# Row gathers of the sparse attention tiles: completion tracking moved from two per-parity semaphores to four rotating lanes with one gather in flight on each

A Trainium2 kernel in raw Bass, reviewed for correctness before it was run.

## The reference

~~~python
import numpy as np
import jax
import jax.numpy as jnp
def _softmax(x, axis=-1):
    return jax.nn.softmax(x, axis=axis)
def _gelu(x):
    return jax.nn.gelu(x, approximate=True)
def _silu(x):
    return jax.nn.silu(x)
def _sigmoid(x):
    return jax.nn.sigmoid(x)
def _layernorm(x, axis=-1, eps=1e-5):
    m = jnp.mean(x, axis=axis, keepdims=True)
    v = jnp.var(x, axis=axis, keepdims=True)
    return (x - m) / jnp.sqrt(v + eps)
def _scatter_add(tgt, idx, src, axis=0):
    return tgt.at[idx].add(src)
def _segment_sum(src, seg, n):
    return jax.ops.segment_sum(src, seg, n)
kernel_name = 'mk_adj_preln_d1_adj_256_b18c82'
def setup_inputs(seed: int = 0):
    np.random.seed(seed)
    _w = jnp.asarray
    def _rec_inputs():
        import jax
        import jax.numpy as jnp
        _gk = jax.random.key(seed)
        x = -0.000929 + 1 * jax.random.normal(jax.random.fold_in(_gk, 1), (8192, 256), jnp.float32)
        _w = (1.0 + jnp.arange(8192, dtype=jnp.float32)) ** -0.5
        _w = _w / _w.mean()
        _pij = jnp.clip(0.00195312 * _w[:, None] * _w[None, :], 0.0, 1.0)
        _a = jax.random.uniform(jax.random.fold_in(_gk, 2), (8192, 8192)) < _pij
        _a = jnp.logical_or(_a, jnp.eye(8192, dtype=bool))
        _af = _a.astype(jnp.float32)
        _af = _af * jax.random.uniform(jax.random.fold_in(_gk, 3), (8192, 8192), jnp.float32, 0.05, 1)
        adj = _af
        return x, adj
    x, adj = _rec_inputs()
    def _L0_gnn_setup():
        import jax, jax.numpy as jnp
        import numpy as np
        N = 4096
        IN = 256
        H = 8
        D = 32
        ALPHA = 0.2
        key = jax.random.key(seed)
        ks = jax.random.split(key, 9)
        xav = lambda k, sh: jax.random.normal(k, sh, jnp.float32) * np.float32(np.sqrt(2.0 / (sh[0] + sh[-1])))
        return {'x': jax.random.normal(ks[0], (N, IN), jnp.float32), 'adj_matrix': jax.random.uniform(ks[1], (N, N), jnp.float32), 'W': xav(ks[2], (H * D, IN)), 'We': xav(ks[3], (H, 1)), 'be': jnp.zeros((H,), jnp.float32), 'a_src': xav(ks[4], (H, D)), 'a_dst': xav(ks[5], (H, D)), 'Wr': xav(ks[6], (H * D, IN)), 'br': jnp.zeros((H * D,), jnp.float32)}
    _L0_gnn_all = _L0_gnn_setup()
    _L0_gnn_in = {k: v for k, v in _L0_gnn_all.items() if k in ('W', 'We', 'be', 'a_src', 'a_dst', 'Wr', 'br', )}
    del _L0_gnn_all
    return {
        "x": x,
        "adj": adj,
        "L0_gnn_W": _L0_gnn_in["W"],
        "L0_gnn_We": _L0_gnn_in["We"],
        "L0_gnn_be": _L0_gnn_in["be"],
        "L0_gnn_a_src": _L0_gnn_in["a_src"],
        "L0_gnn_a_dst": _L0_gnn_in["a_dst"],
        "L0_gnn_Wr": _L0_gnn_in["Wr"],
        "L0_gnn_br": _L0_gnn_in["br"],
    }
def reference(x, adj, L0_gnn_W, L0_gnn_We, L0_gnn_be, L0_gnn_a_src, L0_gnn_a_dst, L0_gnn_Wr, L0_gnn_br):
    import jax
    import jax.numpy as jnp
    def _L0_gnn_ref(x, adj_matrix, W, We, be, a_src, a_dst, Wr, br):
        import jax, jax.numpy as jnp
        import numpy as np
        N = 4096
        IN = 256
        H = 8
        D = 32
        ALPHA = 0.2
        n = x.shape[0]
        h = (x @ W.T).reshape(n, H, D)
        s_src = jnp.einsum('nhd,hd->nh', h, a_src)
        s_dst = jnp.einsum('nhd,hd->nh', h, a_dst)
        attn = s_src[:, None, :] + s_dst[None, :, :]
        attn = attn + adj_matrix[:, :, None] * We[:, 0] + be
        mask = (adj_matrix > 0)[:, :, None]
        attn = jnp.where(mask, attn, -jnp.inf)
        attn = jax.nn.leaky_relu(attn, ALPHA)
        attn = jax.nn.softmax(attn, axis=1)
        h_out = jnp.einsum('ijh,jhd->ihd', attn, h).reshape(n, H * D)
        return h_out + x @ Wr.T + br
    h = jnp.maximum(_layernorm(x, axis=-1), 0.0)
    x = x + _L0_gnn_ref(h, adj, L0_gnn_W, L0_gnn_We, L0_gnn_be, L0_gnn_a_src, L0_gnn_a_dst, L0_gnn_Wr, L0_gnn_br)
    return x
_drawn_inputs = setup_inputs
def setup_inputs(seed=0):
    import zlib
    import numpy as np
    out = dict(_drawn_inputs(seed))
    spreads = {'L0_gnn_be': (0.0, 2.0), 'L0_gnn_br': (0.0, 0.1)}
    factors = {'L0_gnn_We': 2.95, 'L0_gnn_a_src': 2.996}
    for name, (base, spread) in spreads.items():
        noise = np.random.default_rng([zlib.crc32(name.encode()), seed]).standard_normal(out[name].shape)
        drawn = base * np.exp(spread * noise) if base else spread * noise
        out[name] = jnp.asarray(drawn.astype(out[name].dtype))
    for name, factor in factors.items():
        out[name] = (out[name] * factor).astype(out[name].dtype)
    return out
~~~

## The kernel before

This version passed the check below.

Parts that the change does not touch are left out, as marked.

~~~python
from contextlib import ExitStack
import numpy as np
import concourse.bass as bass
from concourse import mybir
ALU = mybir.AluOpType
ACT = mybir.ActivationFunctionType
F32 = mybir.dt.float32
U32 = mybir.dt.uint32
I32 = mybir.dt.int32
AX_X = mybir.AxisListType.X
P = 128
N = 8192
IN = 256
H = 8
D = 32
HD = H * D
TILES = N // P
UNITS = TILES // 2
ROW = HD + H
ALPHA = 0.2
EPS = 1e-5
NEG = -1e30
PAD = 64
JBITS = 17
LOW = (1 << JBITS) - 1
GSLOTS = 94
PIECES = 8
PIECE = N // PIECES
FIRST = 1
PHASES = [(1, 2, 75, 45, 2.2), (2, 3, 61, 30, 1.8), (3, 4, 58, 22, 1.8), (4, 5, 50, 22, 1.8), (5, 6, 44, 22, 1.8),
          (6, 7, 42, 22, 1.8), (7, 8, 40, 22, 1.8), (8, 14, 36, 18, 1.6), (14, 20, 29, 14, 1.8),
          (20, 32, 25, 14, 1.8), (32, 54, 23, 9, 1.8), (54, 60, 22, 9, 1.8), (60, 64, 18, 9, 1.8)]
PHASES = [(t, t + 1, K, segs, power) for t0, t1, K, segs, power in PHASES for t in range(t0, t1)]
KMAX = 8 * (max(p[2] for p in PHASES) // 8 + 1)
VMAX = 8 * max(p[3] for p in PHASES)
DVE_PRE_END = 20
GROUP = 8
HALF = N // 2
class Phase:
    def __init__(self, spec, landed):
        self.t0, self.t1, self.K, self.segs, self.power = spec
        self.n = self.t1 - self.t0
        self.c0 = self.t0 - FIRST
        self.rounds = self.K // 8 + 1
        self.act_slots = 10 if self.K < 20 or self.K > 38 else 14 if self.K < 32 else 16
        self.dve_pre = self.t0 < DVE_PRE_END
        self.parts = 2 if self.K < 30 else 3 if self.K < 40 else 8
        self.landed = landed
        self.loop = self.n > 1
    def dve_parts(self):
        n = self.K - self.act_slots
        cuts = [n * i // self.parts for i in range(self.parts + 1)]
        return list(zip(cuts[:-1], cuts[1:]))
    def slots(self, b, lo, hi):
        if self.loop:
            return [(lo, self.half[b] + lo, hi - lo)]
        at, n = (self.start + lo) % GSLOTS, hi - lo
        first = min(n, GSLOTS - at)
        return [(lo, at, first)] + ([(lo + first, 0, n - first)] if n > first else [])
    def slot(self, b, k):
        return self.slots(b, k, k + 1)[0][1]
def plan():
    landed, phases, at, owner, half = [0, 0], [], 0, [None] * GSLOTS, None
    part_sums = 0
    for spec in PHASES:
        ph = Phase(spec, list(landed))
        assert ph.n == 1 or ph.n >= 4 and ph.n % 2 == 0
        ph.parts_before = sum(q.n * q.parts for q in phases)
        ph.act_before = sum(q.n * q.act_slots for q in phases)
        if ph.loop:
            if half is None:
                first = ph.c0 % 2
                half = [0, GSLOTS // 2] if first == 0 else [GSLOTS // 2, 0]
                for c in (ph.c0, ph.c0 + 1):
                    assert all(o is None or o[2] < c for o in owner[half[c % 2]:half[c % 2] + GSLOTS // 2 - (c == ph.c0)])
            assert ph.K <= GSLOTS // 2
            ph.half = half
        else:
            assert half is None
            ph.start = at
            ph.free_at = [owner[ph.slot(0, k)] for k in range(ph.K)]
            for n, (lo, hi) in enumerate(ph.dve_parts()):
                for k in range(lo, hi):
                    owner[ph.slot(0, k)] = ("part_sum", part_sums + n + 1, ph.c0 + 1)
            for k in range(ph.K - ph.act_slots, ph.K):
                owner[ph.slot(0, k)] = ("tile_sum", ph.c0 + 1, ph.c0 + 1)
            part_sums += ph.parts
            at = (at + ph.K) % GSLOTS
        for c in range(ph.c0, ph.c0 + ph.n):
            landed[c % 2] += 16 * ph.K
        phases.append(ph)
    return phases
def segments(n, power):
    bounds = [0]
    for s in range(1, n + 1):
        bounds.append(max(bounds[-1] + 8, int(round(N * (s / n) ** power))))
    return bounds
def gat_kernel(nc, x, adj, W, We, be, a_src, a_dst, Wr, br, out):
    table = nc.dram_tensor("table", (N + PAD, ROW), F32, kind="Internal").ap()
    resid = nc.dram_tensor("resid", (N, HD), F32, kind="Internal").ap()
    dst_rows = nc.dram_tensor("dst_rows", (H, N), F32, kind="Internal").ap()
    with ExitStack() as ctx:
        phases = plan()
        def sb(name, shape, dt=F32):
            return ctx.enter_context(nc.sbuf_tensor(name, shape, dt))
        def sem(name):
            return ctx.enter_context(nc.semaphore(name))
        banks = ctx.enter_context(nc.psum_tensor("banks", [P, 8, 512], F32))
        ps_hnT = banks[:, 0:2, :].rearrange("p u (b n) -> p u b n", b=2)
        ps_hd = banks[:, 2:6, 0:ROW + H].rearrange("p (u b) n -> p u b n", u=2)
        ps_dst = banks[:, 2:6, 384:512].rearrange("p (u b) n -> p u b n", u=2)
        ps_res = banks[:, 6:8, :].rearrange("p u (b n) -> p u b n", b=2)
        ps_w, ps_w2 = banks[:, 6, :], banks[:, 7, :]
        ps_sum = banks[:, 0:2, 0:HD]
        ps_pt = [banks[:, q, :] for q in (2, 3, 6, 7)]
        ps_acc = banks[0:D, 4:6, 0:P]
        ps_out = banks[:, 4:6, 256:256 + D]
        ps_flag, ps_flag_row = banks[:, 6, :], banks[:, 7, :]
        ident = sb("ident", [P, P])
        ones = sb("ones", [P, P])
# ... lines 121 to 124 left out
        we_all = sb("we_all", [P, H])
        seg_base = {(n, w): sb(f"seg_base{n}", [P, n * 8]) for n, w in sorted({(ph.segs, ph.power) for ph in phases})}
        s_all = sb("s_all", [P, TILES, H])
        flags = sb("flags", [P, TILES])
# ... lines 129 to 131 left out
        adj_sb = sb("adj_sb", [P, 2, N])
        gath = sb("gath", [P, GSLOTS, ROW])
        work = sb("work", [P, max(5 * VMAX + 4 * KMAX, 2 * TILES * D)])
        val8, idx8, jpad, key_lo, key_hi = (work[:, i * VMAX:(i + 1) * VMAX] for i in range(5))
# ... lines 136 to 150 left out
        gflat = gath[:, :, :].rearrange("p k r -> p (k r)")
        at = [0]
        def part(width):
            at[0] += width
            return gflat[:, at[0] - width:at[0]]
        w_sb = part(2 * IN).rearrange("p (q n) -> p q n", q=2)
        wr_sb = part(2 * IN).rearrange("p (q n) -> p q n", q=2)
# ... lines 158 to 162 left out
        rt_sb = part(2 * 2 * HD).rearrange("p (u b n) -> p u b n", u=2, b=2)
        dst_sb = part(2 * 2 * P).rearrange("p (u b n) -> p u b n", u=2, b=2)
        stat = part(4 * 12).rearrange("p (u b n) -> p u b n", u=4, b=2)
        mv = part(4 * 4).rearrange("p (u b n) -> p u b n", u=4, b=2)
        rstd = part(4 * 2).rearrange("p (u b) -> p u b", u=4)
        sdev = part(4 * 2).rearrange("p (u b) -> p u b", u=4)
        assert at[0] <= GSLOTS * ROW
        bias_m = gflat[:, 0:N]
        dst_bc = gflat[:, N:2 * N]
        u_sb = [adj_sb[:, 1, :], gflat[:, 2 * N:3 * N]]
        a_t = adj_sb[:, 0, :]
        pt_sb = [pre[:, 0, 0:512], pre[:, 1, 0:512], w_all[:, 0, 0:512], w_all[:, 1, 0:512]]
        h_sb = [work[:, 0:TILES * D], work[:, TILES * D:2 * TILES * D]]
        ot_sb = sb("ot_sb", [D, 2, P])
        umax = sb("umax", [P, 2])
        ushift = sb("ushift", [P, 2])
        uleak = sb("uleak", [P, 2])
        nmax = sb("nmax", [P, 2])
        uden2 = sb("uden2", [P, 2, 2])
        uden = sb("uden", [P, 2])
        urec = sb("urec", [P, 2])
        dres = prob[:, 0:HD]
        dout = prob[:, HD:2 * HD]
        S = {n: sem(n) for n in (
            "ones_set", "held", "ident_set", "blk_zero", "blk_in", "w_in", "small_in", "wt_done", "wt_copied",
            "x_in0", "x_in1", "x_in2", "x_in3", "x_free", "bn_done", "mv_done", "sd_done", "eps_set", "rstd_done", "hn_done", "hnT_ps", "hnT_done",
            "proj_done", "hd_copied", "dst_copied", "s_done", "res_done", "br_added",
            "hd_out0", "hd_out1", "res_out0", "res_out1", "dst_out0", "dst_out1", "gath_zero", "pad_out", "base_set",
            "adj_in0", "adj_in1", "maxed", "scanned", "jadd", "jshift", "keyed", "masked_keys", "sorted_",
            "dec1", "dec2", "decoded", "az1", "az2", "pre_done", "flag_a", "flag_b",
            "gath_in0", "gath_in1", "z1", "z2", "z3", "z_ready", "exped", "summed_p", "recip", "normed",
            "weighted", "part_sum", "tile_sum", "out_copied", "out_st0", "out_st1", "res_in0", "res_in1",
            "fl_t", "fl_max", "fl_row", "fl_ready", "gr_ready", "act_weighted", "flag_init",
            "d_adj", "d_free", "d_mask", "d_ot", "d_oT", "d_dst0", "d_dst1", "d_w", "d_h0", "d_h1", "d_acc", "d_u1", "d_m1", "d_m2", "d_m", "d_leak", "d_own", "d_src", "d_exp",
            "d_tr", "d_ev", "d_used", "d_pv", "d_sum", "d_rec", "d_fin", "d_res", "d_out")}
        def hold(eng, semaphore, value):
            eng.wait_ge(semaphore, value)
            eng.sem_inc(S["held"], 1)
        def flagged_tiles(eng, body):
            with eng.Fori(0, TILES // GROUP) as gr:
                some = eng.value_load(group_row[0:1, bass.ds(gr, 1)], min_val=0, max_val=1)
                with eng.If(some > 0):
                    with eng.Fori(0, GROUP) as r:
                        t = gr * GROUP + r
                        flag = eng.value_load(flag_row[0:1, bass.ds(t, 1)], min_val=0, max_val=1)
                        with eng.If(flag > 0):
                            body(eng, t)
        def prepare(eng, e, ph, c, t, b):
            K = ph.K
            pv = pre[:, b, 0:K * H].rearrange("p (k h) -> p k h", h=H)
            e.tensor_tensor(pv, aval[:, b, 0:K].bitcast(F32).unsqueeze(2).to_broadcast([P, K, H]),
                            we_all[:, :].unsqueeze(1).to_broadcast([P, K, H]), ALU.mult).then_inc(S["az1"], 1)
            eng.wait_ge(S["az1"], c + 1)
            e.tensor_tensor(pv, pv, s_all[:, bass.ds(t, 1), :].to_broadcast([P, K, H]), ALU.add
                            ).then_inc(S["az2"], 1)
            eng.wait_ge(S["az2"], c + 1)
            e.tensor_tensor(pv, pv, off_mask[:, b, 0:K].unsqueeze(2).to_broadcast([P, K, H]), ALU.add
                            ).then_inc(S["pre_done"], 1)
        load_adj = lambda t: adj[bass.ts(t, P), :]
        by_unit = lambda a, u: a[bass.ts(u, 2 * P), :].rearrange("(b p) n -> p b n", p=P)
        block = ctx.enter_context(nc.Block())
        @block.sync
        def _(sp):
# ... lines 226 to 237 left out
            with sp.Fori(0, UNITS // 4) as i:
                for q in range(4):
                    u = 4 * i + q
                    sp.wait_ge(S["x_free"], u + 1)
                    sp.dma_start(x_sb[:, q, :, :], by_unit(x, u)).then_inc(S[f"x_in{q}"], 16)
            for ph in phases:
                def load(j):
                    t, c = j + ph.t0, j + ph.c0
                    b = (ph.c0 + (j if isinstance(j, int) else parity)) % 2
                    if not isinstance(c, int) or c >= 2:
                        sp.wait_ge(S["scanned"], c - 1)
                    for n in range(PIECES):
                        cols = slice(n * PIECE, (n + 1) * PIECE)
                        sp.dma_start(adj_sb[:, b, cols], load_adj(t)[:, cols]).then_inc(S[f"adj_in{b}"], 16)
                if not ph.loop:
                    load(0)
                else:
                    with sp.Fori(0, ph.n // 2) as i:
                        for parity in range(2):
# ... lines 257 to 262 left out
            def dense_tile(sp, t):
# ... lines 264 to 267 left out
                    with sp.Fori(0, H // 2) as hp:
                        for b in range(2):
# ... lines 270 to 277 left out
                            sp.dma_start(h_sb[b][:, :].rearrange("p (c d) -> p c d", d=D),
                                         table[PAD:, :].rearrange("(c p) r -> p c r", p=P)[:, :, bass.ts(h, D)]
                                         ).then_inc(S[f"d_h{b}"], 16)
                    sp.reg_add(done, done, 1)
            flagged_tiles(sp, dense_tile)
        @block.gpsimd
        def _(pool):
# ... lines 285 to 288 left out
            for (n, power), base in seg_base.items():
                bounds = segments(n, power)
                for s in range(n):
                    last = pool.memset(base[:, 8 * s:8 * s + 8], float(bounds[s] + PAD))
            last.then_inc(S["base_set"], 1)
            pool.wait_ge(S["ones_set"], 1)
# ... lines 295 to 297 left out
            with pool.Fori(0, UNITS // 2) as i:
                for q in range(2):
                    u = 2 * i + q
                    pool.wait_ge(S["hd_copied"], u + 1)
                    pool.dma_start(by_unit(table[PAD:, :], u), hd_sb[:, q, :, 0:ROW]).then_inc(S[f"hd_out{q}"], 16)
                    pool.wait_ge(S["dst_copied"], u + 1)
                    pool.dma_start(dst_rows[:, bass.ts(u, 2 * P)].rearrange("h (b p) -> h b p", b=2),
                                   dst_sb[0:H, q, :, :]).then_inc(S[f"dst_out{q}"], 16)
                    pool.wait_ge(S["res_done"], u + 1)
                    nc.gpsimd.tensor_tensor(rt_sb[:, q, :, :], rt_sb[:, q, :, :],
                                            br_all[:, :].unsqueeze(1).to_broadcast([P, 2, HD]), ALU.add
                                            ).then_inc(S["br_added"], 1)
                    pool.wait_ge(S["br_added"], u + 1)
                    pool.dma_start(by_unit(resid, u), rt_sb[:, q, :, :]).then_inc(S[f"res_out{q}"], 16)
            for b in range(2):
                for q in ("hd_out", "dst_out", "res_out"):
                    pool.wait_ge(S[f"{q}{b}"], 16 * (UNITS // 2))
            pool.memset(gflat, 0.0).then_inc(S["gath_zero"], 1)
            pool.wait_ge(S["gath_zero"], 1)
            pool.dma_start(table[0:PAD, :], gath[0:PAD, 0, :]).then_inc(S["pad_out"], 16)
            pool.wait_ge(S["pad_out"], 16)
            def gather(ph, j, b):
                c, t, K = j + ph.c0, j + ph.t0, ph.K
                pool.wait_ge(S["decoded"], c + 1)
                if not ph.dve_pre:
                    prepare(pool, nc.gpsimd, ph, c, t, b)
                waited = {"part_sum": 0, "tile_sum": 0}
                if ph.loop:
                    hold(pool, S["tile_sum"], c - 1)
                for k in range(K):
                    if not ph.loop and ph.free_at[k]:
                        summed, value, _ = ph.free_at[k]
                        if value > waited[summed]:
                            waited[summed] = value
                            pool.wait_ge(S[summed], value)
                    pool.indirect_dma_start(
                        gath[:, ph.slot(b, k), :], None, table[:, :],
                        bass.IndirectOffsetOnAxis(ap=offs[:, b, k:k + 1], axis=0),
                        bounds_check=N + PAD - 1, oob_is_err=False).then_inc(S[f"gath_in{b}"], 16)
            for ph in phases:
                if not ph.loop:
                    gather(ph, 0, ph.c0 % 2)
                else:
                    with pool.Fori(0, ph.n // 2) as i:
                        for q in range(2):
                            gather(ph, 2 * i + q, (ph.c0 + q) % 2)
            done = pool.alloc_register("dense_pool")
            pool.reg_mov(done, 0)
            pool.wait_ge(S["gr_ready"], 1)
            def dense_tile(pool, t):
                    n = pool.snap(done)
                    hold(pool, S["d_mask"], n + 1)
                    with pool.Fori(0, H) as h:
                        for r in range(2):
                            pool.wait_ge(S[f"d_dst{r}"], n * (16 * H) + (h * 16 + 16))
                            half = slice(r * HALF, (r + 1) * HALF)
                            nc.gpsimd.tensor_tensor(dst_bc[:, half], dst_bc[:, half], bias_m[:, half], ALU.add
                                                    ).then_inc(S["d_w"], 1)
                    pool.reg_add(done, done, 1)
            flagged_tiles(pool, dense_tile)
        @block.vector
        def _(dve):
            v = nc.vector
            for c in range(2):
                dve.wait_ge(S["wt_done"], c + 1)
                v.tensor_copy(w_all[:, c, 0:HD], ps_w[:, 0:HD])
                v.tensor_copy(w_all[:, c, 272:528], ps_w[:, HD:2 * HD])
                v.tensor_copy(w_all[:, c, HD:HD + 16], ps_w2[:, 0:16]).then_inc(S["wt_copied"], 1)
            dve.sem_inc(S["x_free"], 4)
            dve.wait_ge(S["small_in"], 48)
            def normalize(u, q):
                i = u // 4 if isinstance(u, int) else u >> 2
                dve.wait_ge(S[f"x_in{q}"], 16 * i + 16)
                for b in range(2):
# ... lines 372 to 379 left out
                dve.wait_ge(S["rstd_done"], u + 1)
                if not isinstance(u, int) or u >= 2:
                    dve.wait_ge(S["hnT_ps"], u - 1)
                for b in range(2):
# ... lines 384 to 386 left out
            def add_biases(u, q):
                dve.wait_ge(S["hd_copied"], u + 1)
                v.tensor_tensor(s_all[:, bass.ts(u, 2), :], hd_sb[:, q % 2, :, ROW:ROW + H],
                                be_all[:, :].unsqueeze(1).to_broadcast([P, 2, H]), ALU.add).then_inc(S["s_done"], 1)
                if not isinstance(u, int):
                    dve.wait_ge(S[f"res_out{q % 2}"], (u >> 1) * 16)
                elif u >= 2:
# ... lines 394 to 411 left out
            sorted_before, r = [], 0
            for ph in phases:
                sorted_before.append(r)
                r += ph.n * 2 * ph.rounds
            def halved(c):
                return c // 2 if isinstance(c, int) else c >> 1
            def find(p, j, b):
                ph = phases[p]
                c = j + ph.c0
                VN = 8 * ph.segs
                bounds = segments(ph.segs, ph.power)
# ... lines 423 to 439 left out
                dve.wait_ge(S["masked_keys"], c + 1)
                v.tensor_scalar(idx8[:, 0:VN], jpad[:, 0:VN], JBITS, None, ALU.logical_shift_left
                                ).then_inc(S["jshift"], 1)
                dve.wait_ge(S["jshift"], c + 1)
# ... lines 444 to 449 left out
            def sort_step(p, j, m):
                ph = phases[p]
                K, R, VN, q = ph.K, ph.rounds, 8 * ph.segs, m // 2
                kl, kh = key_lo[:, 0:VN].bitcast(F32), key_hi[:, 0:VN].bitcast(F32)
# ... lines 454 to 459 left out
                elif q < R - 1:
                    v.match_replace(kl, sl, kl, 0.0)
                    v.match_replace(kh, sh, kh, 0.0).then_inc(S["sorted_"], 1)
                else:
                    v.tensor_scalar(jcol[:, 0:K], slot_lo[:, 0:K], JBITS, None, ALU.logical_shift_right
                                    ).then_inc(S["sorted_"], 1)
            def decode(p, j, b):
                ph = phases[p]
                c, t, K = j + ph.c0, j + ph.t0, ph.K
                hold(dve, S["sorted_"], j * (2 * ph.rounds) + (sorted_before[p] + 2 * ph.rounds))
                v.tensor_scalar(far[:, 0:K], jcol[:, 0:K], 1.0, float(2 * N), ALU.is_lt, ALU.mult)
                v.tensor_scalar(off_mask[:, b, 0:K], jcol[:, 0:K], 1.0, NEG, ALU.is_lt, ALU.mult
                                ).then_inc(S["dec1"], 1)
                v.tensor_scalar(ahi[:, 0:K], slot_hi[:, 0:K], JBITS, 0x7FFFFFFF, ALU.logical_shift_left,
                                ALU.bitwise_and).then_inc(S["dec2"], 1)
                dve.wait_ge(S["dec1"], c + 1)
                v.tensor_tensor(offs[:, b, 0:K], jcol[:, 0:K], far[:, 0:K], ALU.add)
                dve.wait_ge(S["dec2"], c + 1)
                v.scalar_tensor_tensor(out=aval[:, b, 0:K], in0=slot_lo[:, 0:K], scalar=LOW, in1=ahi[:, 0:K],
                                       op0=ALU.bitwise_and, op1=ALU.bitwise_or).then_inc(S["decoded"], 1)
                dve.wait_ge(S["flag_a"], c + 1)
                v.tensor_tensor(flags[:, bass.ds(t, 1)], flag8[:, :], slot_lo[:, K:K + 1].bitcast(F32), ALU.max
                                ).then_inc(S["flag_b"], 1)
                if ph.dve_pre:
                    dve.wait_ge(S["decoded"], c + 1)
                    prepare(dve, v, ph, c, t, b)
            def softmax_step(p, j, b, m):
                ph = phases[p]
                c, K = j + ph.c0, ph.K
                z, pr = pre[:, b, 0:K * H], prob[:, 0:K * H]
                zv, prv = (w.rearrange("p (k h) -> p k h", h=H) for w in (z, pr))
                zh, prh = (w.rearrange("p (k h) -> p h k", h=H) for w in (z, pr))
                if m == 0:
                    if isinstance(j, int):
                        turn = (j - (b - ph.c0) % 2) // 2
                    else:
                        turn = j >> 1
                    dve.wait_ge(S[f"gath_in{b}"], turn * (16 * K) + (ph.landed[b] + 16 * K))
                    dve.wait_ge(S["pre_done"], c + 1)
                    for k, at, n in ph.slots(b, 0, K):
                        last = v.tensor_tensor(zv[:, k:k + n, :], zv[:, k:k + n, :], gath[:, at:at + n, HD:ROW], ALU.add)
                    last.then_inc(S["z1"], 1)
                elif m == 1:
                    dve.wait_ge(S["z1"], c + 1)
                    v.scalar_tensor_tensor(out=z, in0=z, scalar=ALPHA, in1=z, op0=ALU.mult, op1=ALU.max
                                           ).then_inc(S["z2"], 1)
                elif m == 2:
                    dve.wait_ge(S["z2"], c + 1)
                    v.tensor_reduce(rmax[:, :], zh, AX_X, ALU.max).then_inc(S["z3"], 1)
                elif m == 3:
                    dve.wait_ge(S["z3"], c + 1)
                    v.tensor_tensor(zv, zv, rmax[:, :].unsqueeze(1).to_broadcast([P, K, H]), ALU.subtract
                                    ).then_inc(S["z_ready"], 1)
                elif m == 5:
                    dve.wait_ge(S["exped"], c + 1)
                    v.tensor_reduce(rsum[:, :], prh, AX_X, ALU.add).then_inc(S["summed_p"], 1)
                elif m == 6:
                    dve.wait_ge(S["summed_p"], c + 1)
                    v.reciprocal(rinv[:, :], rsum[:, :]).then_inc(S["recip"], 1)
                elif m == 7:
                    dve.wait_ge(S["recip"], c + 1)
                    v.tensor_tensor(prv, prv, rinv[:, :].unsqueeze(1).to_broadcast([P, K, H]), ALU.mult
                                    ).then_inc(S["normed"], 1)
            def weight(p, j, b):
                ph = phases[p]
                c = j + ph.c0
                dve.wait_ge(S["normed"], c + 1)
                for lo, hi in ph.dve_parts():
                    for k, at, n in ph.slots(b, lo, hi):
                        gv = gath[:, at:at + n, 0:HD].rearrange("p k (h d) -> p k h d", d=D)
                        pb = prob[:, k * H:(k + n) * H].rearrange("p (k h) -> p k h", h=H)
                        last = v.tensor_tensor(gv, gv, pb.unsqueeze(3).to_broadcast([P, n, H, D]), ALU.mult)
                    last.then_inc(S["weighted"], 1)
            par = lambda ph, q: (ph.c0 + q) % 2
            order = [(p, j) for p, ph in enumerate(phases) for j in range(ph.n)]
            def step(p, j, b, pn, jn):
                steps = 0 if pn is None else 2 * phases[pn].rounds
                if pn is not None:
                    find(pn, jn, b)
                for m in range(max(steps, 8)):
# ... lines 540 to 542 left out
                weight(p, j, b)
                if pn is not None:
                    decode(pn, jn, b)
            for c in range(2):
                p, j = order[c]
                find(p, j, c)
                for m in range(2 * phases[p].rounds):
                    sort_step(p, j, m)
                decode(p, j, c)
            for p, ph in enumerate(phases):
                if ph.loop:
                    with dve.Fori(0, ph.n // 2 - 1) as i:
                        for q in range(2):
                            step(p, 2 * i + q, par(ph, q), p, 2 * i + (q + 2))
                for j in range(ph.n - 2 if ph.loop else 0, ph.n):
                    c = ph.c0 + j
                    step(p, j, c % 2, *(order[c + 2] if c + 2 < len(order) else (None, None)))
            dve.wait_ge(S["fl_t"], 1)
            v.tensor_reduce(flagT[:, :], ps_flag[0:TILES, 0:P], AX_X, ALU.max).then_inc(S["fl_max"], 1)
            dve.wait_ge(S["fl_row"], 1)
            v.tensor_scalar(flag_row[:, :], ps_flag_row[0:1, 0:TILES], 0.0, None, ALU.is_gt).then_inc(S["fl_ready"], 1)
            dve.wait_ge(S["fl_ready"], 1)
            v.tensor_reduce(group_row[:, :], flag_row[:, :].rearrange("p (g r) -> p g r", r=GROUP), AX_X, ALU.max
# ... lines 566 to 569 left out
            def dense_tile(dve, t):
# ... lines 571 to 574 left out
                    def scores(g, h, b):
# ... lines 576 to 583 left out
                        for r in range(2):
                            hold(dve, S["d_src"] if r else S["d_own"], g + 1)
                            hold(dve, S["d_w"], g * 2 + (r + 1))
                            v.tensor_tensor_reduce(u[r], u[r], dst_bc[:, r * HALF:(r + 1) * HALF], 1.0, -3e38,
# ... lines 588 to 596 left out
                        dve.wait_ge(S["d_m2"], g + 1)
                        v.tensor_scalar(nmax[:, b:b + 1], uleak[:, b:b + 1], -1.0, None, ALU.mult
                                        ).then_inc(S["d_m"], 1)
                        leak(1)
# ... lines 601 to 612 left out
                    G = n * H
# ... lines 614 to 626 left out
        def _(act):
# ... lines 628 to 635 left out
            def copies(u, q):
                act.wait_ge(S["proj_done"], u + 1)
                if not isinstance(u, int) or u >= 2:
                    half = u // 2 if isinstance(u, int) else u >> 1
                    act.wait_ge(S[f"hd_out{q % 2}"], half * 16)
                    act.wait_ge(S[f"dst_out{q % 2}"], half * 16)
                    act.wait_ge(S["s_done"], u - 1)
                s.activation(hd_sb[:, q % 2, :, :], ps_hd[:, q % 2, :, :], ACT.Copy).then_inc(S["hd_copied"], 1)
# ... lines 644 to 665 left out
            def exps(p, j, b):
                ph = phases[p]
                c, K = j + ph.c0, ph.K
                act.wait_ge(S["z_ready"], c + 1)
                s.activation(prob[:, 0:K * H], pre[:, b, 0:K * H], ACT.Exp).then_inc(S["exped"], 1)
                act.wait_ge(S["normed"], c + 1)
                for k in range(K - ph.act_slots, K):
                    for h in range(H):
# ... lines 674 to 676 left out
            def store(p, j, b):
                ph = phases[p]
                c, t = j + ph.c0, j + ph.t0
                act.wait_ge(S["tile_sum"], c + 1)
                if not isinstance(c, int):
                    act.wait_ge(S[f"out_st{b}"], (c >> 1) * 16)
                elif c >= 2:
                    act.wait_ge(S[f"out_st{b}"], c // 2 * 16)
                s.activation(out_sb[:, b, :], ps_sum[:, b, :], ACT.Copy).then_inc(S["out_copied"], 1)
                if not isinstance(t, int) or t + 2 < TILES:
                    load_res(t + 2, b)
                act.wait_ge(S["out_copied"], c + 1)
                act.dma_start(out[bass.ts(t, P), :], out_sb[:, b, :]).then_inc(S[f"out_st{b}"], 16)
            load_res(FIRST, 0)
            load_res(FIRST + 1, 1)
            par = lambda ph, q: (ph.c0 + q) % 2
            exps(0, 0, 0)
            for p, ph in enumerate(phases):
                if ph.loop:
                    with act.Fori(0, ph.n // 2 - 1) as i:
# ... lines 697 to 700 left out
                    store(p, ph.n - 2, par(ph, 0))
                if p + 1 < len(phases):
                    exps(p + 1, 0, par(phases[p + 1], 0))
                store(p, ph.n - 1, par(ph, ph.n - 1))
            for b in range(2):
# ... lines 706 to 709 left out
            def dense_tile(act, t):
                    n = act.snap(done)
                    def edge_scores(g, h, b):
                        hold(act, S["d_pv"], g + 1)
                        half = slice(HALF, N)
                        s.activation(u_sb[b][:, half], a_t[:, half], ACT.Identity, scale=we_all[:, bass.ds(h, 1)],
                                     bias=s_all[:, bass.ds(t, 1), bass.ds(h, 1)].rearrange("p a h -> p (a h)")
                                     ).then_inc(S["d_src"], 1)
# ... lines 718 to 723 left out
                    def sums_out(g, b):
                        act.wait_ge(S["d_acc"], g + 1)
                        s.activation(ot_sb[:, b, :], ps_acc[:, b, :], ACT.Copy).then_inc(S["d_ot"], 1)
                    def head(g, h, b, first=False, last=False):
                        exponentials(g, b, 0)
                        if not first:
# ... lines 730 to 738 left out
                    G = n * H
# ... lines 740 to 754 left out
        def _(pe):
# ... lines 756 to 769 left out
            pe.wait_ge(S["wt_copied"], 2)
            def turn(u, q):
                pe.wait_ge(S["hn_done"], u + 1)
                for b in range(2):
# ... lines 774 to 777 left out
            def maps(u, q):
                pe.wait_ge(S["hnT_done"], u + 1)
                if not isinstance(u, int) or u >= 2:
                    pe.wait_ge(S["dst_copied"], u - 1)
                    pe.wait_ge(S["res_done"], u - 1)
# ... lines 783 to 793 left out
                last.then_inc(S["proj_done"], 1)
            turn(0, 0)
            for u in range(1, 4):
                turn(u, u)
                maps(u - 1, u - 1)
            with pe.Fori(1, UNITS // 4) as i:
                for q in range(4):
                    turn(4 * i + q, q)
                    maps(4 * i + (q - 1), (q - 1) % 4)
            maps(UNITS - 1, 3)
            def tile_sums(ph, j, b):
                c, K = j + ph.c0, ph.K
                pe.wait_ge(S[f"res_in{b}"], (c // 2 if isinstance(c, int) else c >> 1) * 16 + 16)
                if not isinstance(c, int) or c >= 2:
                    pe.wait_ge(S["out_copied"], c - 1)
                m.matmul(ps_sum[:, b, :], ident[:, :], res_sb[:, b, :], start=True, stop=False)
                for n, (lo, hi) in enumerate(ph.dve_parts()):
                    pe.wait_ge(S["weighted"], j * ph.parts + (ph.parts_before + n + 1))
                    for k in range(lo, hi):
                        last = m.matmul(ps_sum[:, b, :], ident[:, :], gath[:, ph.slot(b, k), 0:HD],
                                        start=False, stop=False)
                    if not ph.loop:
                        last.then_inc(S["part_sum"], 1)
                for n in range(ph.act_slots):
                    k = K - ph.act_slots + n
                    pe.wait_ge(S["act_weighted"], j * ph.act_slots + (ph.act_before + n + 1))
                    last = m.matmul(ps_sum[:, b, :], ident[:, :], gath[:, ph.slot(b, k), 0:HD],
                                    start=False, stop=(k == K - 1))
                last.then_inc(S["tile_sum"], 1)
            for ph in phases:
                if not ph.loop:
                    tile_sums(ph, 0, ph.c0 % 2)
                else:
                    with pe.Fori(0, ph.n // 2) as i:
                        for q in range(2):
                            tile_sums(ph, 2 * i + q, (ph.c0 + q) % 2)
            pe.wait_ge(S["flag_b"], TILES - FIRST)
            m.transpose(ps_flag[0:TILES, 0:P], flags[:, :], ident[:, :]).then_inc(S["fl_t"], 1)
# ... lines 832 to 839 left out
            def dense_tile(pe, t):
                    n = pe.snap(done)
                    def turn_back(g, b):
                        hold(pe, S["d_ot"], g + 1)
                        m.transpose(ps_out[:, b, :], ot_sb[:, b, :], ident[0:D, 0:D]).then_inc(S["d_oT"], 1)
                    def head(h, b, landed, first=False):
                        g = n * H + h
                        pe.wait_ge(S[f"d_h{b}"], n * (16 * H // 2) + landed)
                        hv = h_sb[b][:, :].rearrange("p (c d) -> p c d", d=D)
                        def weighted(q):
# ... lines 850 to 879 left out
_INS = ["x", "adj", "L0_gnn_W", "L0_gnn_We", "L0_gnn_be", "L0_gnn_a_src", "L0_gnn_a_dst", "L0_gnn_Wr", "L0_gnn_br"]
_OUTS = [((N, HD), "float32")]
def kernel(**inputs):
# ... lines 883 to 888 left out
    for name in _INS:
        a = _np.ascontiguousarray(inputs[name])
        arrays[f"in_{name}_dram"] = a
        args.append(nc.dram_tensor(f"in_{name}_dram", a.shape, _mybir.dt.from_np(a.dtype), kind="ExternalInput").ap())
    for i, (shape, dtype) in enumerate(_OUTS):
        dt = _mybir.dt.from_np(_np.dtype(dtype))
        args.append(nc.dram_tensor(f"out_{i}_dram", shape, dt, kind="ExternalOutput").ap())
# ... lines 896 to 900 left out
~~~

## The change

Each 128-row tile gathers its K neighbour rows from the DRAM table with K indirect DMAs. Their completions now rotate over four semaphores, `landed0` to `landed3`, by a gather number that runs over all tiles. GpSimd waits for the previous gather of a lane before it issues the next one there, so every semaphore has at most one DMA in flight and each multiple of 16 stands for one known gather. The softmax waits until every lane has reached the count that covers all gathers up to the end of its tile.

~~~diff
--- before.py
+++ after.py
@@ -23,8 +23,9 @@
 PAD = 64
 JBITS = 17
 LOW = (1 << JBITS) - 1
 GSLOTS = 94
+LANES = 4
 PIECES = 8
 PIECE = N // PIECES
 FIRST = 1
 PHASES = [(1, 2, 75, 45, 2.2), (2, 3, 61, 30, 1.8), (3, 4, 58, 22, 1.8), (4, 5, 50, 22, 1.8), (5, 6, 44, 22, 1.8),
@@ -36,17 +37,17 @@
 DVE_PRE_END = 20
 GROUP = 8
 HALF = N // 2
 class Phase:
-    def __init__(self, spec, landed):
+    def __init__(self, spec, g0):
         self.t0, self.t1, self.K, self.segs, self.power = spec
         self.n = self.t1 - self.t0
         self.c0 = self.t0 - FIRST
         self.rounds = self.K // 8 + 1
         self.act_slots = 10 if self.K < 20 or self.K > 38 else 14 if self.K < 32 else 16
         self.dve_pre = self.t0 < DVE_PRE_END
         self.parts = 2 if self.K < 30 else 3 if self.K < 40 else 8
-        self.landed = landed
+        self.g0 = g0
         self.loop = self.n > 1
     def dve_parts(self):
         n = self.K - self.act_slots
         cuts = [n * i // self.parts for i in range(self.parts + 1)]
@@ -59,12 +60,12 @@
         return [(lo, at, first)] + ([(lo + first, 0, n - first)] if n > first else [])
     def slot(self, b, k):
         return self.slots(b, k, k + 1)[0][1]
 def plan():
-    landed, phases, at, owner, half = [0, 0], [], 0, [None] * GSLOTS, None
+    gathers, phases, at, owner, half = 0, [], 0, [None] * GSLOTS, None
     part_sums = 0
     for spec in PHASES:
-        ph = Phase(spec, list(landed))
+        ph = Phase(spec, gathers)
         assert ph.n == 1 or ph.n >= 4 and ph.n % 2 == 0
         ph.parts_before = sum(q.n * q.parts for q in phases)
         ph.act_before = sum(q.n * q.act_slots for q in phases)
         if ph.loop:
@@ -85,10 +86,9 @@
             for k in range(ph.K - ph.act_slots, ph.K):
                 owner[ph.slot(0, k)] = ("tile_sum", ph.c0 + 1, ph.c0 + 1)
             part_sums += ph.parts
             at = (at + ph.K) % GSLOTS
-        for c in range(ph.c0, ph.c0 + ph.n):
-            landed[c % 2] += 16 * ph.K
+        gathers += ph.K
         phases.append(ph)
     return phases
 def segments(n, power):
     bounds = [0]
@@ -189,9 +189,9 @@
             "proj_done", "hd_copied", "dst_copied", "s_done", "res_done", "br_added",
             "hd_out0", "hd_out1", "res_out0", "res_out1", "dst_out0", "dst_out1", "gath_zero", "pad_out", "base_set",
             "adj_in0", "adj_in1", "maxed", "scanned", "jadd", "jshift", "keyed", "masked_keys", "sorted_",
             "dec1", "dec2", "decoded", "az1", "az2", "pre_done", "flag_a", "flag_b",
-            "gath_in0", "gath_in1", "z1", "z2", "z3", "z_ready", "exped", "summed_p", "recip", "normed",
+            "landed0", "landed1", "landed2", "landed3", "z1", "z2", "z3", "z_ready", "exped", "summed_p", "recip", "normed",
             "weighted", "part_sum", "tile_sum", "out_copied", "out_st0", "out_st1", "res_in0", "res_in1",
             "fl_t", "fl_max", "fl_row", "fl_ready", "gr_ready", "act_weighted", "flag_init",
             "d_adj", "d_free", "d_mask", "d_ot", "d_oT", "d_dst0", "d_dst1", "d_w", "d_h0", "d_h1", "d_acc", "d_u1", "d_m1", "d_m2", "d_m", "d_leak", "d_own", "d_src", "d_exp",
             "d_tr", "d_ev", "d_used", "d_pv", "d_sum", "d_rec", "d_fin", "d_res", "d_out")}
@@ -329,12 +329,15 @@
                         summed, value, _ = ph.free_at[k]
                         if value > waited[summed]:
                             waited[summed] = value
                             pool.wait_ge(S[summed], value)
+                    lane, turn = (ph.g0 + k) % LANES, (ph.g0 + k) // LANES
+                    if turn:
+                        pool.wait_ge(S[f"landed{lane}"], 16 * turn)
                     pool.indirect_dma_start(
                         gath[:, ph.slot(b, k), :], None, table[:, :],
                         bass.IndirectOffsetOnAxis(ap=offs[:, b, k:k + 1], axis=0),
-                        bounds_check=N + PAD - 1, oob_is_err=False).then_inc(S[f"gath_in{b}"], 16)
+                        bounds_check=N + PAD - 1, oob_is_err=False).then_inc(S[f"landed{lane}"], 16)
             for ph in phases:
                 if not ph.loop:
                     gather(ph, 0, ph.c0 % 2)
                 else:
@@ -489,13 +492,10 @@
                 z, pr = pre[:, b, 0:K * H], prob[:, 0:K * H]
                 zv, prv = (w.rearrange("p (k h) -> p k h", h=H) for w in (z, pr))
                 zh, prh = (w.rearrange("p (k h) -> p h k", h=H) for w in (z, pr))
                 if m == 0:
-                    if isinstance(j, int):
-                        turn = (j - (b - ph.c0) % 2) // 2
-                    else:
-                        turn = j >> 1
-                    dve.wait_ge(S[f"gath_in{b}"], turn * (16 * K) + (ph.landed[b] + 16 * K))
+                    for lane in range(LANES):
+                        dve.wait_ge(S[f"landed{lane}"], 16 * ((ph.g0 + K - lane + LANES - 1) // LANES))
                     dve.wait_ge(S["pre_done"], c + 1)
                     for k, at, n in ph.slots(b, 0, K):
                         last = v.tensor_tensor(zv[:, k:k + n, :], zv[:, k:k + n, :], gath[:, at:at + n, HD:ROW], ALU.add)
                     last.then_inc(S["z1"], 1)
~~~

## The check

The check is the build for the chip, then a run in the instruction-level simulator with its race detector on. The run must end, and the outputs must be finite and agree with the reference within bounds. The ways it can end:

A. it passes
B. a data race: two accesses to the same memory (SBUF, PSUM or DRAM) that nothing orders, a PSUM bank conflict among them
C. a semaphore race: a wait that different increments can meet, or an increment or clear that is not ordered with a wait and can change what the wait sees
D. deadlock or hang: instructions wait on each other for ever, whether the build finds the cycle, the simulator stops, or the run times out
E. NaN or inf turns up in an output or on the way
F. wrong values: finite, but they differ from the reference by more than the check allows
G. a read of memory that was never written or still holds another tile's data, or an access out of bounds
H. the build refuses the kernel: no space, an operand or instruction that the hardware rules do not allow, or a check of the builder such as low-precision accumulation
I. the chip stops the program with an error

## The review, before the run

**Lane numbering.** The second `PHASES` assignment expands every entry to `(t, t + 1, ...)`. Every phase therefore has `n == 1`, `loop` is False, and all 63 phases call `gather(ph, 0, ...)` with Python integers. `gathers += ph.K` would be wrong for a phase of several tiles, and the lane turn would not advance inside a `Fori`, but no such phase exists here.

**GpSimd wait.** Gather number i = g0 + k has lane i % 4 and turn i // 4. Exactly `turn` earlier gathers used that lane, so `pool.wait_ge(S[f"landed{lane}"], 16 * turn)` asks for all of them. Increments on a lane form a chain: the next DMA is not issued before the previous one's full 16 has arrived. The Trainium skill's page "DMA: Bandwidth & Descriptors" says only the full 16 means the data landed, and asks for one semaphore per in-flight slot. This code satisfies both.

**VectorE wait.** The value is `16 * ((ph.g0 + K - lane + LANES - 1) // LANES)`.
- For the first tile (g0 = 0, K = 75) the counts are 19, 19, 19 and 18, which sum to 75.
- The second tile (g0 = 75, K = 61) starts on lane 3 with turn 18, a wait for 288. That equals the 18 gathers already on lane 3. Its end is 136, giving 34 on each lane.

The formula is the number of i below g0 + K with i % 4 equal to the lane, so it holds for every tile.

**Lanes shared between neighbouring tiles.** The old scheme separated tiles c and c + 1 by parity. GpSimd may now issue tile c + 1 while VectorE still waits for tile c. A later gather cannot supply a missing increment of tile c, because it is not issued on that lane until the missing one has landed. This place deserves the least trust for a semaphore race, and the chain closes it.

**Buffers used again.**
- `gath` slots: the `free_at` waits on `part_sum` and `tile_sum` are unchanged and still come before each DMA. PE and ScalarE reach gathered rows only through `weighted` and `normed`, which follow VectorE's lane waits.
- `offs[:, b]` is rewritten by `decode` for tile c + 2, after `step` for tile c has waited for all lanes. Every DMA that reads the old offsets has finished by then.
- `pre[:, b]` has the same producers and waits as before. `pre_done` still precedes the addition.

**Deadlock.** GpSimd's new waits depend only on DMAs that it has already issued, so they add no edge to another compute engine. The first gather on each lane skips its wait through `if turn`. With 75 + 61 gathers against 94 slots, the second tile still waits for sums of the first. Those sums need only the first tile's gathers, which were issued earlier. VectorE's targets never exceed the gathers issued for its own tile and earlier tiles.

**Semaphore count and values.** The listed names come to 109, two more than before. The Trainium skill's "Architecture — The Big Picture" gives 256 per core. There are 1770 gathers in all, so a lane ends near 16 × 443 = 7088, about half of what each old counter reached.

**Names.** `S["gath_in..."]` and `ph.landed` are gone, and the diff replaces every visible use. A use in the omitted lines would raise an error at build, but none is indicated. The `landed` parameter in the PE dense `head` is a separate local.

**Wait fan-in.** The first softmax step now has five waits before its instruction. The ScalarE `copies` function already places four in a row, so the style is accepted.

**Numerics, shapes and initialisation.** The same rows reach the same slots, and the arithmetic and accumulation order are unchanged. Four gathers in flight may be slower, but the check does not measure speed.

The remaining risk is an omitted use of a removed name, or a strict reading of the shared lanes by the detector.

A 89%, B 2%, C 3%, D 2%, E 0.5%, F 0.5%, G 0.5%, H 2%, I 0.5%

Forecast: A

## The result

The version passed the check. It also gave the right result on a Trainium2 chip.

## An earlier try

An earlier version of this change failed with a semaphore race:

~~~text
SemaphoreRace: Pool (I-1062) waits for semaphore $154 gath_in0 >= 16, which can be met by Pool (I-1050) (incremented it to 16) and also by Pool (I-1059) (incremented it to 64): on hardware the wait may pass after either.
~~~

From that version to this one:

~~~diff
--- before.py
+++ after.py
@@ -18,59 +18,59 @@
 UNITS = TILES // 2
 ROW = HD + H
 ALPHA = 0.2
 EPS = 1e-5
 NEG = -1e30
 PAD = 64
 JBITS = 17
 LOW = (1 << JBITS) - 1
 GSLOTS = 94
+LANES = 4
 PIECES = 8
 PIECE = N // PIECES
-AHEAD = 4
 FIRST = 1
 PHASES = [(1, 2, 75, 45, 2.2), (2, 3, 61, 30, 1.8), (3, 4, 58, 22, 1.8), (4, 5, 50, 22, 1.8), (5, 6, 44, 22, 1.8),
           (6, 7, 42, 22, 1.8), (7, 8, 40, 22, 1.8), (8, 14, 36, 18, 1.6), (14, 20, 29, 14, 1.8),
           (20, 32, 25, 14, 1.8), (32, 54, 23, 9, 1.8), (54, 60, 22, 9, 1.8), (60, 64, 18, 9, 1.8)]
 PHASES = [(t, t + 1, K, segs, power) for t0, t1, K, segs, power in PHASES for t in range(t0, t1)]
 KMAX = 8 * (max(p[2] for p in PHASES) // 8 + 1)
 VMAX = 8 * max(p[3] for p in PHASES)
 DVE_PRE_END = 20
 GROUP = 8
 HALF = N // 2
 class Phase:
-    def __init__(self, spec, landed):
+    def __init__(self, spec, g0):
         self.t0, self.t1, self.K, self.segs, self.power = spec
         self.n = self.t1 - self.t0
         self.c0 = self.t0 - FIRST
         self.rounds = self.K // 8 + 1
         self.act_slots = 10 if self.K < 20 or self.K > 38 else 14 if self.K < 32 else 16
         self.dve_pre = self.t0 < DVE_PRE_END
         self.parts = 2 if self.K < 30 else 3 if self.K < 40 else 8
-        self.landed = landed
+        self.g0 = g0
         self.loop = self.n > 1
     def dve_parts(self):
         n = self.K - self.act_slots
         cuts = [n * i // self.parts for i in range(self.parts + 1)]
         return list(zip(cuts[:-1], cuts[1:]))
     def slots(self, b, lo, hi):
         if self.loop:
             return [(lo, self.half[b] + lo, hi - lo)]
         at, n = (self.start + lo) % GSLOTS, hi - lo
         first = min(n, GSLOTS - at)
         return [(lo, at, first)] + ([(lo + first, 0, n - first)] if n > first else [])
     def slot(self, b, k):
         return self.slots(b, k, k + 1)[0][1]
 def plan():
-    landed, phases, at, owner, half = [0, 0], [], 0, [None] * GSLOTS, None
+    gathers, phases, at, owner, half = 0, [], 0, [None] * GSLOTS, None
     part_sums = 0
     for spec in PHASES:
-        ph = Phase(spec, list(landed))
+        ph = Phase(spec, gathers)
         assert ph.n == 1 or ph.n >= 4 and ph.n % 2 == 0
         ph.parts_before = sum(q.n * q.parts for q in phases)
         ph.act_before = sum(q.n * q.act_slots for q in phases)
         if ph.loop:
             if half is None:
                 first = ph.c0 % 2
                 half = [0, GSLOTS // 2] if first == 0 else [GSLOTS // 2, 0]
                 for c in (ph.c0, ph.c0 + 1):
                     assert all(o is None or o[2] < c for o in owner[half[c % 2]:half[c % 2] + GSLOTS // 2 - (c == ph.c0)])
@@ -81,20 +81,19 @@
             ph.start = at
             ph.free_at = [owner[ph.slot(0, k)] for k in range(ph.K)]
             for n, (lo, hi) in enumerate(ph.dve_parts()):
                 for k in range(lo, hi):
                     owner[ph.slot(0, k)] = ("part_sum", part_sums + n + 1, ph.c0 + 1)
             for k in range(ph.K - ph.act_slots, ph.K):
                 owner[ph.slot(0, k)] = ("tile_sum", ph.c0 + 1, ph.c0 + 1)
             part_sums += ph.parts
             at = (at + ph.K) % GSLOTS
-        for c in range(ph.c0, ph.c0 + ph.n):
-            landed[c % 2] += 16 * ph.K
+        gathers += ph.K
         phases.append(ph)
     return phases
 def segments(n, power):
     bounds = [0]
     for s in range(1, n + 1):
         bounds.append(max(bounds[-1] + 8, int(round(N * (s / n) ** power))))
     return bounds
 def gat_kernel(nc, x, adj, W, We, be, a_src, a_dst, Wr, br, out):
     table = nc.dram_tensor("table", (N + PAD, ROW), F32, kind="Internal").ap()
@@ -185,19 +184,19 @@
         dres = prob[:, 0:HD]
         dout = prob[:, HD:2 * HD]
         S = {n: sem(n) for n in (
             "ones_set", "held", "ident_set", "blk_zero", "blk_in", "w_in", "small_in", "wt_done", "wt_copied",
             "x_in0", "x_in1", "x_in2", "x_in3", "x_free", "bn_done", "mv_done", "sd_done", "eps_set", "rstd_done", "hn_done", "hnT_ps", "hnT_done",
             "proj_done", "hd_copied", "dst_copied", "s_done", "res_done", "br_added",
             "hd_out0", "hd_out1", "res_out0", "res_out1", "dst_out0", "dst_out1", "gath_zero", "pad_out", "base_set",
             "adj_in0", "adj_in1", "maxed", "scanned", "jadd", "jshift", "keyed", "masked_keys", "sorted_",
             "dec1", "dec2", "decoded", "az1", "az2", "pre_done", "flag_a", "flag_b",
-            "gath_in0", "gath_in1", "z1", "z2", "z3", "z_ready", "exped", "summed_p", "recip", "normed",
+            "landed0", "landed1", "landed2", "landed3", "z1", "z2", "z3", "z_ready", "exped", "summed_p", "recip", "normed",
             "weighted", "part_sum", "tile_sum", "out_copied", "out_st0", "out_st1", "res_in0", "res_in1",
             "fl_t", "fl_max", "fl_row", "fl_ready", "gr_ready", "act_weighted", "flag_init",
             "d_adj", "d_free", "d_mask", "d_ot", "d_oT", "d_dst0", "d_dst1", "d_w", "d_h0", "d_h1", "d_acc", "d_u1", "d_m1", "d_m2", "d_m", "d_leak", "d_own", "d_src", "d_exp",
             "d_tr", "d_ev", "d_used", "d_pv", "d_sum", "d_rec", "d_fin", "d_res", "d_out")}
         def hold(eng, semaphore, value):
             eng.wait_ge(semaphore, value)
             eng.sem_inc(S["held"], 1)
         def flagged_tiles(eng, body):
             with eng.Fori(0, TILES // GROUP) as gr:
@@ -317,34 +316,33 @@
             pool.wait_ge(S["gath_zero"], 1)
             pool.dma_start(table[0:PAD, :], gath[0:PAD, 0, :]).then_inc(S["pad_out"], 16)
             pool.wait_ge(S["pad_out"], 16)
             def gather(ph, j, b):
                 c, t, K = j + ph.c0, j + ph.t0, ph.K
                 pool.wait_ge(S["decoded"], c + 1)
                 if not ph.dve_pre:
                     prepare(pool, nc.gpsimd, ph, c, t, b)
                 waited = {"part_sum": 0, "tile_sum": 0}
-                q = phases.index(ph)
                 if ph.loop:
                     hold(pool, S["tile_sum"], c - 1)
                 for k in range(K):
                     if not ph.loop and ph.free_at[k]:
                         summed, value, _ = ph.free_at[k]
                         if value > waited[summed]:
                             waited[summed] = value
                             pool.wait_ge(S[summed], value)
-                    if q or k >= AHEAD:
-                        back, row = (ph, k - AHEAD) if k >= AHEAD else (phases[q - 1], phases[q - 1].K + k - AHEAD)
-                        pool.wait_ge(S[f"gath_in{back.c0 % 2}"], back.landed[back.c0 % 2] + 16 * (row + 1))
+                    lane, turn = (ph.g0 + k) % LANES, (ph.g0 + k) // LANES
+                    if turn:
+                        pool.wait_ge(S[f"landed{lane}"], 16 * turn)
                     pool.indirect_dma_start(
                         gath[:, ph.slot(b, k), :], None, table[:, :],
                         bass.IndirectOffsetOnAxis(ap=offs[:, b, k:k + 1], axis=0),
-                        bounds_check=N + PAD - 1, oob_is_err=False).then_inc(S[f"gath_in{b}"], 16)
+                        bounds_check=N + PAD - 1, oob_is_err=False).then_inc(S[f"landed{lane}"], 16)
             for ph in phases:
                 if not ph.loop:
                     gather(ph, 0, ph.c0 % 2)
                 else:
                     with pool.Fori(0, ph.n // 2) as i:
                         for q in range(2):
                             gather(ph, 2 * i + q, (ph.c0 + q) % 2)
             done = pool.alloc_register("dense_pool")
             pool.reg_mov(done, 0)
@@ -489,23 +487,20 @@
                     dve.wait_ge(S["decoded"], c + 1)
                     prepare(dve, v, ph, c, t, b)
             def softmax_step(p, j, b, m):
                 ph = phases[p]
                 c, K = j + ph.c0, ph.K
                 z, pr = pre[:, b, 0:K * H], prob[:, 0:K * H]
                 zv, prv = (w.rearrange("p (k h) -> p k h", h=H) for w in (z, pr))
                 zh, prh = (w.rearrange("p (k h) -> p h k", h=H) for w in (z, pr))
                 if m == 0:
-                    if isinstance(j, int):
-                        turn = (j - (b - ph.c0) % 2) // 2
-                    else:
-                        turn = j >> 1
-                    dve.wait_ge(S[f"gath_in{b}"], turn * (16 * K) + (ph.landed[b] + 16 * K))
+                    for lane in range(LANES):
+                        dve.wait_ge(S[f"landed{lane}"], 16 * ((ph.g0 + K - lane + LANES - 1) // LANES))
                     dve.wait_ge(S["pre_done"], c + 1)
                     for k, at, n in ph.slots(b, 0, K):
                         last = v.tensor_tensor(zv[:, k:k + n, :], zv[:, k:k + n, :], gath[:, at:at + n, HD:ROW], ALU.add)
                     last.then_inc(S["z1"], 1)
                 elif m == 1:
                     dve.wait_ge(S["z1"], c + 1)
                     v.scalar_tensor_tensor(out=z, in0=z, scalar=ALPHA, in1=z, op0=ALU.mult, op1=ALU.max
                                            ).then_inc(S["z2"], 1)
                 elif m == 2:
~~~

## Why

The pass rests on each lane having one DMA in flight. Three versions that differ on this point are compared here.

**The parity version that passed.** All K gathers of a tile raised one `gath_in` semaphore, and VectorE waited only for the running total up to the tile's end. The next tile of the same parity could not add to it early. GpSimd first needs `pool.wait_ge(S["decoded"], c + 1)`, and `decode(pn, jn, b)` for that tile stands after VectorE's own wait for the current one.

**The earlier try that failed.** It kept the parity semaphores and added waits for part of a total. In the first tile q is 0, so the first such wait stands before gather k = 4. There `row` is 0 and the wait is `gath_in0 >= 16`. Gathers 0 to 3 may all be in flight on that semaphore. The tool names an increment to 16 and one to 64, the counts of a first and a fourth gather, as both able to meet the wait. A count of 16 did not say which gather had landed.

**This version, on GpSimd.** Gather i uses lane i % 4. From the second gather of a lane on, it is issued only after `pool.wait_ge(S[f"landed{lane}"], 16 * turn)`, where `turn` is the number of earlier gathers on that lane. Every multiple of 16 therefore belongs to one gather.

**This version, on VectorE.** The target `16 * ((ph.g0 + K - lane + LANES - 1) // LANES)` counts the gathers of a lane below g0 + K. The first tile gives 19, 19, 19 and 18, together 75. Neighbouring tiles now share lanes, and both first tiles are decoded before the first `step`. Gather 75, the second tile's first, falls on lane 3. It cannot stand in for a missing increment of the first tile, because its own wait of 16 × 18 = 288 is exactly VectorE's target for that lane.

**Slots and offsets.** The `free_at` waits on `part_sum` and `tile_sum` still precede the gathers into slots used again. `offs[:, b]` is rewritten in `decode`, after VectorE has waited on all four lanes.

**Progress.** A lane wait asks only for gathers that stand earlier in GpSimd's own code. It adds no dependence on another compute engine.

Small slips that would break it, none of them run:
- Without the GpSimd lane wait, gather 75 could raise `landed3` while an earlier gather of that lane is pending. VectorE's 288 could then be met by the wrong DMA.
- With `(ph.g0 + K) // LANES` as the count, the first tile would ask for 18 on every lane. Gathers 72, 73 and 74 would be read without a wait.
- Without `- lane`, the last tile would ask for 443 gathers on every lane. Of 1770 gathers, lanes 2 and 3 carry 442 each, so `landed2` stops at 7072 and VectorE would wait for 7088 for ever.
- If `PHASES` were not expanded to single tiles, `gathers += ph.K` would count one tile of a phase of several, and neither `turn` nor the targets would advance in a `Fori`.

The evidence does not settle whether four lanes are needed or whether other numbers would pass, nor what the limit does to speed. No run isolates a single line of the change: the move from the failed try replaced the GpSimd waits, the semaphores and VectorE's wait together.

## On a chip

The result says that this version also gave the right result on a Trainium2 chip, so the main question is closed for that run. A simulator pass alone might leave open the descriptor limit of the Pool queue, which the Trainium skill's page "Debugging Trainium Hangs" lists as a cause of hangs. Nothing shown says how near the gathers come to it.

## The review in hindsight

The forecast of a pass was right. The deciding step was: "A later gather cannot supply a missing increment of tile c, because it is not issued on that lane until the missing one has landed." It rests on the chain of one DMA in flight per lane, which the earlier try lacked, and the review worked that chain out from the code. It also named the shared lanes as the place deserving least trust and worked the first two tiles out with numbers.

Checking that the second `PHASES` line makes every phase a single tile was needed too, since `gathers += ph.K` depends on it.

One statement is loose. The review says that PE and ScalarE reach gathered rows "only through `weighted` and `normed`". PE reads the rows scaled by ScalarE through `pe.wait_ge(S["act_weighted"], ...)`. ScalarE itself waits for `normed` before it scales them, so the conclusion stands.

## What to carry to other kernels

When a change adds a wait for part of what a semaphore counts, list every DMA that may be in flight on that semaphore at that moment. If there is more than one, an intermediate multiple of 16 names none of them, and the race detector refused just that in the earlier try. Rotating semaphores removed that ambiguity here, because the issuing engine waits for each in full before it issues the next DMA on it. Then check the consumer's target per semaphore against real totals, above all where the number of DMAs does not divide evenly.
